# A change to a kernel

A Trainium2 kernel in raw Bass. Each change is traced through the code before it is run; then its result is given, and at the end why.

## The inputs

From the reference program:

~~~python
kernel_name = 'mk_gnn_ffn_d2_gnn_r8_e70db1'
~~~

The reference program's inputs, by name, type and shape:

~~~text
x: float32 [6250, 256]
src: int32 [206250]
dst: int32 [206250]
edge_type_500: int32 [206250]
L0_gnn_W1: float32 [256, 256]
L0_gnn_W2: float32 [256, 256]
L0_gnn_b: float32 [256]
L0_ffn_weight: float32 [256, 256]
L0_ffn_bias: float32 [256]
L1_gnn_relation_emb: float32 [500, 256]
L1_gnn_msg_w: float32 [4, 64, 64]
L1_gnn_msg_b: float32 [4, 64]
L1_gnn_upd_w: float32 [4, 64, 64]
L1_gnn_upd_b: float32 [4, 64]
L1_gnn_gate_w: float32 [1, 256]
L1_gnn_gate_b: float32 [1]
L1_ffn_attention_mask: float32 [8, 1, 1, 512]
L1_ffn_wr: float32 [256, 1]
L1_ffn_br: float32 [1]
L1_ffn_w1: float32 [256, 1024]
L1_ffn_b1: float32 [1024]
L1_ffn_w2: float32 [1024, 256]
L1_ffn_b2: float32 [256]
~~~

## The kernel

This version passes the check below. Parts that the changes do not touch are left out, as marked.

~~~python
import concourse.bass as bass
from concourse import mybir
from contextlib import ExitStack
F32 = mybir.dt.float32
BF16 = mybir.dt.bfloat16
F16 = mybir.dt.float16
I32 = mybir.dt.int32
ALU = mybir.AluOpType
ACT = mybir.ActivationFunctionType
AX = mybir.AxisListType.X
P = 128
N = 6250
D = 256
E = 206250
R = 500
H = 1024
NB = -(-N // P)
TAIL = N - (NB - 1) * P
TILES = -(-E // P)
SC = -(-(TILES + NB) // P)
SLOTS = SC * P
FULLC = E // (P * P)
RESTT = (E - FULLC * P * P) // P
RESTE = E - FULLC * P * P - RESTT * P
W = 260
DW = D + 1
PAD_SRC = NB * P - 1
PAD_DST = 1 << 13
HT = H // P
FI = NB // 2 + 1
RING = 16
LEAD = 2
RK = 4
RP = R // RK
REL = RING // 2
HALF = REL // 2
IT = SLOTS // RING
HG = 16
TOP = N // 2 - 1
BITS = 31
EPS = 1e-5
SK = 4
U = 7
G = 8
class Chain:
    def __init__(self, eng, sem):
        self.eng, self.sem, self.base, self.n = eng, sem, 0, 0
    def __call__(self, ins):
        self.n += 1
        ins.then_inc(self.sem, 1)
        self.eng.wait_ge(self.sem, self.base + self.n)
    def issue(self, ins):
        self.n += 1
        ins.then_inc(self.sem, 1)
        return self.base + self.n
    def need(self, mark):
        self.eng.wait_ge(self.sem, mark)
    def enter(self, step, per):
        self.start, self.per = (self.base, self.n), per
        self.base, self.n = self.start[0] + self.start[1] + step * per, 0
    def leave(self, steps):
        assert self.n == self.per, (self.n, self.per)
        self.base, self.n = self.start[0] + self.start[1] + steps * self.per, 0
def program(nc, x, src, dst, etype, w1_0, w2_0, b_0, wf, bf, rel, msg_w, msg_b, upd_w, upd_b,
            gate_w, gate_b, wr, br, w1, b1, w2, b2, out):
    ctx = ExitStack()
    with ctx:
        def sb(name, shape, dt=F32):
            return ctx.enter_context(nc.sbuf_tensor(name, shape, dt))
        def sem(name):
            return ctx.enter_context(nc.semaphore(name))
        edges_d = nc.dram_tensor("edges_d", (SLOTS, 3 * P), I32).ap()
        t1_d = nc.dram_tensor("t1_d", (NB * P, W), F32).ap()
        t2_d = nc.dram_tensor("t2_d", (NB * P, W), F32).ap()
        types_d = nc.dram_tensor("types_d", (SLOTS, P), F16).ap()
        rel_d = nc.dram_tensor("rel_d", (2 * IT, P, HALF * DW), F32).ap()
        relw_d = nc.dram_tensor("relw_d", (R, DW), F32).ap()
        acc_d = nc.dram_tensor("acc_d", (NB * P, W), F32).ap()
        X = sb("X", [P, NB, D])
        accf = sb("accf", [P, NB * W])
        work = sb("work", [P, RING * W + REL * DW + RING * P // 2 + RK * REL * P // 2])
        srci = sb("srci", [P, SLOTS + RING], I32)
        dstf = sb("dstf", [P, SLOTS])
        brow = sb("brow", [1, SLOTS], I32)
        idxs = sb("idxs", [P, RING], I32)
        sel = sb("sel", [P, 4, P])
        acc = accf[:, :].rearrange("p (b w) -> p b w", w=W)
        gath = work[:, 0:RING * W].rearrange("p (k w) -> p k w", w=W)
# ... lines 89 to 112 left out
        hlo = srci[:, :].bitcast(BF16)[:, 0:SLOTS]
        hhi = srci[:, :].bitcast(BF16)[:, SLOTS:2 * SLOTS]
        lo_i = slot_f[:, :, 0:P].bitcast(I32)
        hi_i = dstf[:, :].bitcast(I32).rearrange("p (c e) -> p c e", e=P)
        o = 2 * H
        f1 = work[:, 0:o].rearrange("p (t n) -> p t n", t=2)
        f2 = work[:, o:o + HT * D].rearrange("p (t n) -> p t n", t=HT)
        o += HT * D
        hid = work[:, o:o + 2 * HT * 2 * P].rearrange("p (r t n) -> p r t n", r=2, t=HT)
        relb = sb("relb", [P, 3, RK, DW + 1], BF16)
        tid = sb("tid", [P, RK])
        gw = sb("gw", [P, D])
        gprod = sb("gprod", [P, 2, D])
        gb = sb("gb", [P, 1])
        glog = sb("glog", [P, RK])
        ident = sb("ident", [P, P])
        ones = sb("ones", [P, P])
        iof = sb("iof", [P, P])
        iob = sb("iob", [P, P], BF16)
        zb = sb("zb", [P, P], BF16)
        pidx = sb("pidx", [P, SC])
# ... lines 134 to 141 left out
        zts = sb("zts", [P, 2, 2 * D])
# ... lines 143 to 146 left out
        sm0 = sb("sm0", [P, NB])
        sm1 = sb("sm1", [P, NB])
# ... lines 149 to 175 left out
        b1s = sb("b1s", [P, HT])
        b2s = sb("b2s", [P, D])
        tri = sb("tri", [P, P])
        valid = sb("valid", [P, NB])
        score = sb("score", [P, NB])
        keyed = sb("keyed", [P, NB])
        flag = sb("flag", [P, NB])
        tie = sb("tie", [P, NB])
        pick = sb("pick", [P, NB])
        shift = sb("shift", [P, BITS], I32)
        bit = sb("bit", [P, BITS], I32)
        bitf = sb("bitf", [P, BITS])
        found = sb("found", [P, 1], I32)
        trial = sb("trial", [P, 1], I32)
        step = sb("step", [P, 1], I32)
        hits = sb("hits", [P, 1])
        sign = sb("sign", [P, 1])
        want = sb("want", [P, 1])
        thr = sb("thr", [P, 1])
        need = sb("need", [P, 1])
        def bank(name):
            return ctx.enter_context(nc.psum_tensor(name, [P, 512], F32))
        psE = ctx.enter_context(nc.psum_tensor("psE", [P, 4, 512], F32))
        psT = ctx.enter_context(nc.psum_tensor("psT", [P, 2, 512], F32))
        psY = ctx.enter_context(nc.psum_tensor("psY", [P, 2, 512], F32))
# ... lines 201 to 258 left out
        s_hits = sem("s_hits")
        s_total = sem("s_total")
        s_fz = sem("s_fz")
        s_ftp = sem("s_ftp")
        s_fts = sem("s_fts")
        s_hp = sem("s_hp")
        s_hs = sem("s_hs")
        s_fy = sem("s_fy")
        s_fc = sem("s_fc")
        s_fo = sem("s_fo")
        s_out = sem("s_out")
        s_prv = sem("s_prv")
        s_relw = sem("s_relw")
        s_relwd = sem("s_relwd")
        s_uzero = sem("s_uzero")
        s_uacc = sem("s_uacc")
        s_uload = [sem(f"s_uload{k}") for k in range(SK)]
        s_urows = [sem(f"s_urows{k}") for k in range(SK)]
        s_uold = [sem(f"s_uold{k}") for k in range(SK)]
        s_uput = [sem(f"s_uput{k}") for k in range(SK)]
# ... lines 279 to 288 left out
        def _(sp):
# ... lines 290 to 300 left out
            sp.dma_start(X[:, 0:NB - 1, :], x[0:(NB - 1) * P, :].rearrange("(b p) d -> p b d", p=P)).then_inc(s_x, 16)
            sp.dma_start(X[0:TAIL, NB - 1, :], x[(NB - 1) * P:N, :]).then_inc(s_x, 16)
            sp.wait_ge(s_raw, 16 * 9)
            sp.dma_start(src_t, raw[:, :, :]).then_inc(s_ed, 16)
            sp.dma_start(prv[1:P, :].bitcast(I32), raw[0:P - 1, :, 2 * P - 1],
                         allow_slow_non_contiguous=True).then_inc(s_prv, 16)
            sp.dma_start(prv[0:1, 1:SC].bitcast(I32), raw[P - 1:P, 0:SC - 1, 2 * P - 1],
                         allow_slow_non_contiguous=True).then_inc(s_prv, 16)
            sp.dma_start(w1s[:, :, :], w1_0.rearrange("(t p) n -> p t n", p=P)).then_inc(s_w, 16)
            sp.dma_start(w2s[:, :, :], w2_0.rearrange("(t p) n -> p t n", p=P)).then_inc(s_w, 16)
# ... lines 311 to 316 left out
            for t, a in ((b0s, b_0), (bfs, bf)):
                sp.dma_start(t[:, :], a.rearrange("(o d) -> o d", o=1).broadcast_to([P, D])).then_inc(s_w, 16)
            sp.dma_start(b2s[:, :], b2.rearrange("(o d) -> o d", o=1).broadcast_to([P, D])).then_inc(s_w, 16)
            sp.dma_start(wrs[:, :], wr.rearrange("d o -> o d").broadcast_to([P, D])).then_inc(s_w, 16)
            sp.dma_start(brs[:, :], br.rearrange("(o d) -> o d", o=1).broadcast_to([P, 1])).then_inc(s_w, 16)
            sp.dma_start(b1s[:, :], b1.rearrange("(t p) -> p t", p=P), allow_slow_non_contiguous=True).then_inc(s_w, 16)
            for t, a in ((mbs, msg_b), (ubs, upd_b)):
# ... lines 324 to 333 left out
            def table(layer, dram):
                for c in range(NB // 7):
                    sp.wait_ge(s_trow, layer * NB + 7 * (c + 1))
                    sp.dma_start(dram.rearrange("(b p) w -> p b w", p=P)[:, 7 * c:7 * c + 7, :],
                                 acc[:, 7 * c:7 * c + 7, :]).then_inc(s_td, 16)
            def load_types(p, i, h):
                sp.wait_ge(s_oht, p * 2 * IT + 2 * i + h + 1)
                sp.dma_start(types_w[0:RP, h, :], types_d[bass.ds(RING * i + REL * h, REL), :].rearrange(
                    "(o s) e -> o (s e)", o=1).broadcast_to([RP, REL * P])).then_inc(s_tb[h], 16)
            def store_rows(i, h):
                sp.wait_ge(s_relc, 4 + REL * i + HALF * h + HALF)
                sp.dma_start(rel_d[bass.ds(2 * i + h, 1), :, :].rearrange("o p w -> (o p) w"),
                             relg[:, h, :, :].rearrange("p k w -> p (k w)")).then_inc(s_rst[h], 16)
            def stored(i, h):
                sp.wait_ge(s_rst[h], 16 * i + 16)
                sp.sem_inc(s_rfree, 1)
            def load_rows(i, h):
                sp.wait_ge(s_prod, RING * i + REL * h)
                sp.dma_start(relg[:, h, :, :].rearrange("p k w -> p (k w)"),
                             rel_d[bass.ds(2 * i + h, 1), :, :].rearrange("o p w -> (o p) w")).then_inc(s_rl[h], 16)
            def unordered(layer):
                sp.load(any_drop, unsorted[0:1, 0:1])
                with sp.If_ne(any_drop, 0):
                    sp.wait_ge(s_uzero, layer + 1)
                    sp.dma_start(acc_d.rearrange("(b p) w -> p b w", p=P), acc[:, :, :]).then_inc(s_uacc, 16)
                    sp.wait_ge(s_uacc, 32 * layer + 16)
                    with sp.Fori(0, SLOTS // SK) as i:
                        for k in range(SK):
                            t = SK * i + k
                            edge = edges_d[bass.ds(t, 1), :]
                            sp.dma_start(u_edge, edge.rearrange("o (n e) -> (o e) n", e=P),
                                         allow_slow_non_contiguous=True).then_inc(s_uload[k], 16)
                            sp.dma_start(u_dst, edge[:, P:2 * P].broadcast_to([P, P])).then_inc(s_uload[k], 16)
                            sp.wait_ge(s_uput[k], 16 * (layer * (SLOTS // SK) + i) + 16)
                            sp.sem_inc(s_utile, 1)
                    sp.dma_start(acc[:, :, :], acc_d.rearrange("(b p) w -> p b w", p=P)).then_inc(s_uacc, 16)
                    sp.wait_ge(s_uacc, 32 * layer + 32)
            any_drop = sp.alloc_register("any_drop_sp")
# ... lines 372 to 400 left out
                load_types(1, i + 1, 0)
                load_rows(i + 1, 0)
                load_types(1, i + 1, 1)
                load_rows(i + 1, 1)
            unordered(1)
            sp.wait_ge(s_add, 2 * SLOTS + 4)
            sp.wait_ge(s_oht, 2 * 2 * IT + 2)
            sp.dma_start(f1, w1.rearrange("(t p) n -> p t n", p=P)).then_inc(s_fw, 16)
            sp.dma_start(f2, w2.rearrange("(t p) n -> p t n", p=P)).then_inc(s_fw, 16)
            for c in range(NB // 7):
                sp.wait_ge(s_fo, 2 + 7 * (c + 1))
                b0, full = 7 * c, min(7 * c + 7, NB - 1)
                sp.dma_start(out[b0 * P:full * P, :].rearrange("(b p) d -> p b d", p=P), acc[:, b0:full, 0:D]).then_inc(s_out, 16)
            sp.dma_start(out[(NB - 1) * P:N, :], acc[0:TAIL, NB - 1, 0:D]).then_inc(s_out, 16)
            sp.wait_ge(s_out, 16 * (NB // 7 + 1))
        @block.gpsimd
        def _(pool):
            pool.memset(ident[:, :], 0.0).then_inc(s_pool, 1)
            pool.memset(ones[:, :], 1.0).then_inc(s_const, 1)
            pool.iota(iof[:, :], [[1, P]], base=0, channel_multiplier=0, allow_small_or_imprecise_dtypes=True).then_inc(s_const, 1)
            pool.iota(iob[:, :], [[1, P]], base=0, channel_multiplier=0, allow_small_or_imprecise_dtypes=True).then_inc(s_const, 1)
            pool.iota(pidx[:, :], [[P, SC]], base=0, channel_multiplier=1, allow_small_or_imprecise_dtypes=True).then_inc(s_const, 1)
            pool.memset(zb[:, :], 0.0).then_inc(s_const, 1)
            pool.memset(tri[:, :], 1.0).then_inc(s_pool, 1)
            pool.iota(valid[:, :], [[P, NB]], base=0, channel_multiplier=1, allow_small_or_imprecise_dtypes=True).then_inc(s_const, 1)
            pool.iota(shift[:, :], [[-1, BITS]], base=BITS - 1, channel_multiplier=0).then_inc(s_const, 1)
            pool.iota(tid[:, :], [[RP, RK]], base=0, channel_multiplier=1, allow_small_or_imprecise_dtypes=True).then_inc(s_const, 1)
            pool.wait_ge(s_pool, 2)
            pool.affine_select(out=tri[:, :], in_=tri[:, :], compare_op=ALU.is_gt, fill=0.0, base=0,
# ... lines 430 to 434 left out
            for c in range(SC):
                pool.indirect_dma_start(slot_i[:, c, :], None, edges_d,
                                        bass.IndirectOffsetOnAxis(ap=tpi[:, c:c + 1], axis=0)).then_inc(s_slot, 16)
            pool.wait_ge(s_cvf, SC)
            pool.tensor_tensor(slot_f[:, :, 2 * P:3 * P], slot_f[:, :, 2 * P:3 * P],
                               bp128[:, :].unsqueeze(2).broadcast_to([P, SC, P]), ALU.subtract).then_inc(s_cv, 1)
            pool.wait_ge(s_hl, 1)
            with pool.Fori(0, SLOTS // HG // 2) as i:
                for r in range(2):
                    n = 2 * i + r
                    pool.wait_ge(s_ohh, n + 1)
                    pool.tensor_tensor(dist[:, r, :, :], hhi[:, bass.ds(HG * n, HG)].unsqueeze(2).broadcast_to([P, HG, NB]),
                                       iob[:, 0:NB].unsqueeze(1).broadcast_to([P, HG, NB]), ALU.subtract).then_inc(s_dist, 1)
            def gathers(i, layer, table):
                first = layer * SLOTS
                for k in range(RING):
                    if k % 8 == 0:
                        pool.wait_ge(s_idx, layer * (2 * IT + 2) + k // 8 + 1 + 2 * i)
                    pool.wait_ge(s_mm, first + k + 1 + RING * i)
                    pool.sem_inc(s_turn, 1)
                    pool.wait_ge(s_td, 16 * (NB // 7) * (1 + layer))
                    pool.indirect_dma_start(gath[:, k, :], None, table, bass.IndirectOffsetOnAxis(
                        ap=idxs[:, k:k + 1], axis=0)).then_inc(s_g[k], 16)
            any_drop = pool.alloc_register("any_drop_pool")
            def unordered(layer, table):
                pool.load(any_drop, unsorted[0:1, 0:1])
                with pool.If_ne(any_drop, 0):
                    with pool.Fori(0, SLOTS // SK) as i:
                        for k in range(SK):
                            n = layer * (SLOTS // SK) + i
                            pool.wait_ge(s_uload[k], 32 * n + 32)
                            pool.sem_inc(s_turn, 1)
                            pool.wait_ge(s_td, 16 * (NB // 7) * (1 + layer))
                            pool.indirect_dma_start(u_rows, None, table, bass.IndirectOffsetOnAxis(
                                ap=u_edge[:, 0:1], axis=0)).then_inc(s_urows[k], 16)
                            if layer == 1:
                                pool.wait_ge(s_relwd, 16)
                                pool.indirect_dma_start(u_rel[:, 0:DW], None, relw_d, bass.IndirectOffsetOnAxis(
                                    ap=u_edge[:, 2:3], axis=0)).then_inc(s_urows[k], 16)
                            pool.wait_ge(s_uto, layer * SLOTS + SK * i + k + 1)
                            pool.sem_inc(s_turn, 1)
                            pool.wait_ge(s_uacc, 32 * layer + 16)
                            pool.indirect_dma_start(u_old, None, acc_d, bass.IndirectOffsetOnAxis(
                                ap=u_edge[:, 1:2], axis=0)).then_inc(s_uold[k], 16)
                            pool.wait_ge(s_uadd, layer * SLOTS + SK * i + k + 1)
                            pool.sem_inc(s_turn, 1)
                            pool.wait_ge(s_uacc, 32 * layer + 16)
                            pool.indirect_dma_start(acc_d, bass.IndirectOffsetOnAxis(ap=u_edge[:, 1:2], axis=0),
                                                    u_old, None).then_inc(s_uput[k], 16)
            with pool.Fori(0, IT) as i:
                gathers(i, 0, t1_d)
            unordered(0, t1_d)
            with pool.Fori(0, IT) as i:
                gathers(i, 1, t2_d)
            unordered(1, t2_d)
        @block.tensor
        def _(pe):
            pe.sem_inc(s_hmm, 2)
            pe.sem_inc(s_st, 2)
            pe.sem_inc(s_mm, RING)
            pe.sem_inc(s_rel, REL)
            pe.sem_inc(s_ztp, 2)
            pe.sem_inc(s_y, 2)
            pe.sem_inc(s_ftp, 2)
            pe.sem_inc(s_fy, 2)
# ... lines 500 to 507 left out
            pe.wait_ge(s_cnt, 1)
            nc.tensor.matmul(psY[:, 1, 0:NB + 1], ones[:, :], cnt[:, :], start=True, stop=True).then_inc(s_lo, 1)
            pe.wait_ge(s_tp, 1)
            nc.tensor.transpose(psE[0:SC, 3, 0:P], bp[:, :], ident[:, :]).then_inc(s_bt, 1)
            nc.tensor.matmul(psY[:, 0, 0:NB], zb[:, :], zb[:, 0:NB], start=True, stop=False)
            with pe.Fori(0, SLOTS // HG // 2) as i:
                for r in range(2):
# ... lines 515 to 519 left out
                    ins.then_inc(s_hmm, 1)
            nc.tensor.matmul(psY[:, 0, 0:NB], zb[:, :], zb[:, 0:NB], start=False, stop=True).then_inc(s_hist, 1)
            pe.wait_ge(s_cv, 1)
            for c in range(SC):
# ... lines 524 to 565 left out
            def unordered(layer):
                pe.load(any_drop, unsorted[0:1, 0:1])
                with pe.If_ne(any_drop, 0):
                    with pe.Fori(0, SLOTS // SK) as i:
                        for k in range(SK):
                            n = layer * SLOTS + SK * i + k
                            pe.wait_ge(s_usel, n + 1)
                            if layer == 0:
                                pe.wait_ge(s_urows[k], 16 * i + 16)
                            else:
                                pe.wait_ge(s_uprod, SK * i + k + 1)
                            nc.tensor.matmul(psE[:, 0, 0:DW], sel[:, 0, :], u_rows[:, 0:DW],
                                             start=True, stop=True).then_inc(s_umm, 1)
            def dense(stage, nk, weights):
                first = stage * NB
                def turn(n, par, gap=1):
                    pe.wait_ge(s_z, n + 3)
                    pe.wait_ge(s_zts, n + gap)
                    for t in range(nk):
                        ins = nc.tensor.transpose(psT[:, par, t * P:t * P + P], zst[:, par, t * P:t * P + P], ident[:, :])
                    ins.then_inc(s_ztp, 1)
                def product(n, par, gap=1):
                    pe.wait_ge(s_zts, n + 3)
                    pe.wait_ge(s_yo, n + gap)
                    for t in range(nk):
                        ins = nc.tensor.matmul(psY[:, par, 0:D], zts[:, par, t * P:t * P + P], weights(t),
                                               start=(t == 0), stop=(t == nk - 1))
                    ins.then_inc(s_y, 1)
# ... lines 594 to 613 left out
            pe.wait_ge(s_zts, 2 * NB + 2)
            pe.wait_ge(s_yo, 2 * NB + 2)
            edge_pass(1)
            unordered(1)
            dense(2, 2, lambda t: wt[:, 1, t, :])
            dense(3, 2, lambda t: wt[:, 2, t, :])
            with pe.Fori(0, BITS + 2) as i:
                pe.wait_ge(s_hits, i + 1)
                nc.tensor.matmul(psE[:, 0, 0:1], ones[:, :], hits[:, :], start=True, stop=True).then_inc(s_total, 1)
            pe.wait_ge(s_hits, BITS + 3)
            nc.tensor.matmul(psE[:, 1, 0:NB], tri[:, :], tie[:, :], start=True, stop=True)
            nc.tensor.matmul(psE[:, 2, 0:NB], ones[:, :], tie[:, :], start=True, stop=True).then_inc(s_total, 1)
            def turn(m, par, blocks=2):
                pe.wait_ge(s_fz, m + 3)
                pe.wait_ge(s_fts, m + 1)
                for t in range(2):
                    for q in range(blocks):
                        ins = nc.tensor.transpose(psT[:, par, (2 * t + q) * P:(2 * t + q) * P + P],
                                                  zst[:, par, q * D + t * P:q * D + t * P + P], ident[:, :])
                ins.then_inc(s_ftp, 1)
            def feed(m, par, blocks=2):
                w = blocks * P
                pe.wait_ge(s_fts, m + 3)
                for ht in range(HT):
                    pe.wait_ge(s_hs, HT * m + ht + 1)
                    for t in range(2):
                        ins = nc.tensor.matmul(psE[:, ht % 4, 0:w], f1[:, t, ht * P:ht * P + P],
                                               zts[:, par, 2 * t * P:2 * t * P + w], start=(t == 0), stop=(t == 1))
                    ins.then_inc(s_hp, 1)
                for q in range(blocks):
                    pe.wait_ge(s_fc, 2 * m + q + 1)
                    for ht in range(HT):
                        pe.wait_ge(s_hs, HT * m + ht + 5)
                        ins = nc.tensor.matmul(psY[:, q, 0:D], hid[:, par, ht, q * P:q * P + P], f2[:, ht, :],
                                               start=(ht == 0), stop=(ht == HT - 1))
                    ins.then_inc(s_fy, 1)
            pe.wait_ge(s_fw, 32)
            turn(0, 0)
# ... lines 652 to 656 left out
            turn(FI - 2, 1)
            feed(FI - 3, 0)
            turn(FI - 1, 0, 1)
            feed(FI - 2, 1)
            feed(FI - 1, 0, 1)
        @block.scalar
        def _(act):
            act.sem_inc(s_sc, 2)
            act.sem_inc(s_zts, 2)
            act.sem_inc(s_fts, 2)
            act.sem_inc(s_hs, 4)
            act.sem_inc(s_relc, 4)
            act.sem_inc(s_ohh, 2)
            act.wait_ge(s_const, 10)
            act.wait_ge(s_sq, 1)
            nc.scalar.activation(glog[0:RP, :], glog[0:RP, :], ACT.Sigmoid, bias=gb[0:RP, :]).then_inc(s_sqd, 1)
            act.wait_ge(s_slot, 16 * SC)
            act.wait_ge(s_hl, 1)
            for c in range(SC):
                nc.scalar.copy(slot_f[:, c, P:3 * P], slot_i[:, c, 0:2 * P]).then_inc(s_cvf, 1)
            nc.scalar.copy(types_h, slot_i[:, :, 2 * P:3 * P]).then_inc(s_typ, 1)
            with act.Fori(0, SLOTS // HG // 2) as i:
                for r in range(2):
# ... lines 680 to 688 left out
            for c in range(SC):
                act.wait_ge(s_st, c + 3)
                nc.scalar.copy(srci[:, bass.ts(c, P)], psT[:, c % 2, 0:P])
                nc.scalar.copy(dstf[:, bass.ts(c, P)], psT[:, c % 2, P:2 * P]).then_inc(s_sc, 1)
            act.wait_ge(s_sq, 2)
            nc.scalar.activation(degu[:, :], degu[:, :], ACT.Sqrt).then_inc(s_sqd, 1)
            act.wait_ge(s_sq, 3)
            nc.scalar.activation(rstd[:, :], rstd[:, :], ACT.Sqrt).then_inc(s_sqd, 1)
            def edge_pass(layer):
                def indices(i, h):
                    act.wait_ge(s_mm, layer * SLOTS + 8 * h + 8 + RING * i)
                    nc.scalar.copy(idxs[:, 8 * h:8 * h + 8], srci[:, bass.ds(RING * i + 8 * h, 8)]).then_inc(s_idx, 1)
                indices(0, 0)
                indices(0, 1)
                with act.Fori(0, IT) as i:
                    for h in range(2):
                        if layer == 0:
                            act.wait_ge(s_rfree, 2 * i + h + 1)
                            for j in range(HALF):
                                m = REL * i + HALF * h + j
                                act.wait_ge(s_rel, REL + m + 1)
                                nc.scalar.copy(relg[:, h, j, :], psR[j][:, 0:DW]).then_inc(s_relc, 1)
                        indices(i + 1, h)
            def dense(stage, nk):
                def copy(n, par, gap=1):
                    act.wait_ge(s_ztp, n + 3)
                    act.wait_ge(s_y, n + gap)
                    nc.scalar.copy(zts[:, par, 0:nk * P], psT[:, par, 0:nk * P]).then_inc(s_zts, 1)
                copy(stage * NB, 0, gap=2)
                with act.Fori(0, (NB - 1) // G) as i:
                    for k in range(G):
                        copy(stage * NB + 1 + G * i + k, (k + 1) % 2)
# ... lines 721 to 730 left out
            act.wait_ge(s_sq, 7)
            nc.scalar.activation(rstd[:, :], rstd[:, :], ACT.Sqrt).then_inc(s_sqd, 1)
            edge_pass(1)
            dense(2, 2)
            dense(3, 2)
            act.wait_ge(s_sq, 8)
            nc.scalar.activation(rstd[:, :], rstd[:, :], ACT.Sqrt).then_inc(s_sqd, 1)
            def feed(m, par, blocks=2):
                w = blocks * P
                act.wait_ge(s_ftp, m + 3)
                act.wait_ge(s_fy, 2 * m + 1)
                nc.scalar.copy(zts[:, par, :].rearrange("p (t n) -> p t n", t=2)[:, :, 0:w],
                               psT[:, par, :].rearrange("p (t n) -> p t n", t=2)[:, :, 0:w]).then_inc(s_fts, 1)
                for ht in range(HT):
                    act.wait_ge(s_hp, HT * m + ht + 1)
                    nc.scalar.activation(hid[:, par, ht, 0:w], psE[:, ht % 4, 0:w], ACT.Gelu_apprx_tanh,
                                         bias=b1s[:, ht:ht + 1]).then_inc(s_hs, 1)
            with act.Fori(0, FI // 2) as i:
                feed(2 * i, 0)
                feed(2 * i + 1, 1)
            feed(FI - 1, 0, 1)
        @block.vector
        def _(dve):
# ... lines 754 to 757 left out
            def root(t, ahead):
                roots[0] += 1
                ahead.then_inc(s_sq, 1)
                dve.wait_ge(s_sqd, roots[0] + 1)
                link(v.reciprocal(t, t))
            dve.sem_inc(s_add, 4)
            dve.sem_inc(s_z, 2)
            dve.sem_inc(s_yo, 2)
            dve.sem_inc(s_fz, 2)
            dve.sem_inc(s_fo, 2)
            dve.sem_inc(s_fc, 2)
            dve.sem_inc(s_oht, 2)
            dve.sem_inc(s_prod, 8)
            v.memset(X[:, NB - 1, :], 0.0)
            v.memset(raw[:, FULLC, 0:P], PAD_SRC)
            v.memset(raw[:, FULLC, P:2 * P], PAD_DST)
            v.memset(raw[:, FULLC, 2 * P:3 * P], 0).then_inc(s_pad, 1)
            dve.wait_ge(s_w, 16 * (3 + 32 + 8))
            for m in (1, 2):
# ... lines 777 to 795 left out
            link(ins)
            v.memset(prv[0:1, 0:1].bitcast(I32), 0).then_inc(s_relw, 1)
            for part in range(3):
                link(v.tensor_copy(relb[0:q, part, :, 0:DW], rel_sb[0:q, :, :]))
# ... lines 800 to 803 left out
            dve.wait_ge(s_wt, 1)
            v.tensor_copy(wt[:, :, :, :].rearrange("p m t i -> p m (t i)"), psE[:, 0:3, :]).then_inc(s_wc, 1)
            def moments():
                link(v.tensor_tensor(sm0[:, :], st[:, :, 1], st[:, :, 4], ALU.add))
                link(v.tensor_scalar(mean[:, :], sm0[:, :], 0.5, None, ALU.mult))
                link(v.tensor_tensor(sm0[:, :], st[:, :, 1], st[:, :, 4], ALU.subtract))
                link(v.tensor_tensor(sm0[:, :], sm0[:, :], sm0[:, :], ALU.mult))
                link(v.tensor_tensor(sm1[:, :], st[:, :, 2], st[:, :, 5], ALU.add))
                link(v.tensor_scalar(sm1[:, :], sm1[:, :], 1.0 / D, EPS, ALU.mult, ALU.add))
                root(rstd[:, :], v.scalar_tensor_tensor(rstd[:, :], sm0[:, :], 0.25, sm1[:, :], ALU.mult, ALU.add))
            def normed(out, b):
                return v.tensor_scalar(out, X[:, b, :], mean[:, bass.ds(b, 1)], rstd[:, bass.ds(b, 1)],
                                       ALU.subtract, ALU.mult)
# ... lines 817 to 875 left out
                def one_hots(i, h):
                    dve.wait_ge(s_tb[h], 16 * (layer * IT + i + 1))
                    dve.wait_ge(s_rel, layer * REL * IT + REL * i + HALF * h + HALF)
                    for t in range(RK):
                        ins = v.tensor_scalar(oht[0:RP, h, t, :, :], types[0:RP, h, layer, :, :], tid[0:RP, t:t + 1],
                                              None, ALU.is_equal)
                    ins.then_inc(s_oht, 1)
# ... lines 883 to 920 left out
            def unordered(layer):
                dve.load(any_drop, unsorted[0:1, 0:1])
                with dve.If_ne(any_drop, 0):
                    v.memset(accf[:, :], 0.0).then_inc(s_uzero, 1)
                    with dve.Fori(0, SLOTS // SK) as i:
                        for k in range(SK):
                            n = layer * SLOTS + SK * i + k
                            dve.wait_ge(s_uload[k], 32 * (layer * (SLOTS // SK) + i) + 32)
                            v.tensor_copy(u_dstf, u_dst)
                            v.tensor_copy(u_own, u_edge[:, 1:2]).then_inc(s_uown, 1)
                            dve.wait_ge(s_uown, n + 1)
                            v.tensor_scalar(u_edge[:, 1:2], u_edge[:, 1:2], PAD_SRC, None, ALU.min).then_inc(s_uto, 1)
                            v.tensor_scalar(sel[:, 0, :], u_dstf, u_own, None, ALU.is_equal).then_inc(s_usel, 1)
                            if layer == 1:
                                dve.wait_ge(s_urows[k], 16 * (SLOTS // SK) + 32 * i + 32)
                                v.tensor_tensor(u_rows[:, 0:DW], u_rows[:, 0:DW], u_rel[:, 0:DW],
                                                ALU.mult).then_inc(s_uprod, 1)
                            dve.wait_ge(s_uold[k], 16 * (layer * (SLOTS // SK) + i) + 16)
                            dve.wait_ge(s_umm, n + 1)
                            v.tensor_tensor(u_old[:, 0:DW], u_old[:, 0:DW], psE[:, 0, 0:DW], ALU.add).then_inc(s_uadd, 1)
                    dve.wait_ge(s_uacc, 32 * layer + 32)
# ... lines 942 to 961 left out
            def freed(stage, j):
                dve.wait_ge(s_ztp, stage * NB + j + 1)
            def product(stage, j):
                dve.wait_ge(s_y, stage * NB + j + 3)
            def taken(stage, j):
                dve.wait_ge(s_yo, stage * NB + j + 3)
            def settle():
                link(v.memset(glog[:, 0:1], 0.0))
            def rows0(j, r):
                deg_j = degu[:, bass.ds(j, 1)]
                v.scalar_tensor_tensor(zst[:, r, 0:D], acc[:, j, 0:D], deg_j, tmp[:, r, :], ALU.mult, ALU.add)
                v.scalar_tensor_tensor(zst[:, r, D:2 * D], acc[:, j, 0:D], deg_j, tmp[:, r, :],
                                       ALU.mult, ALU.mult).then_inc(s_z, 1)
            def squares(j):
                v.scalar_tensor_tensor(sqj[:, :], acc[:, j, 0:D], 1.0, acc[:, j, 0:D], ALU.mult, ALU.mult,
                                       accum_out=ssq[:, bass.ds(j, 1)])
# ... lines 978 to 1014 left out
            def rows1(j, r):
                normed(zst[:, r, 0:D], j).then_inc(s_z, 1)
            def moments_of(j):
                v.bn_stats(st[:, j, :], X[:, j, :])
            def step1(j, r, first=False, left=G):
                if left > 1:
                    freed(1, j + 2)
                    rows1(j + 2, r)
                product(1, j)
                v.tensor_tensor(gprod[:, r, :], psY[:, r, 0:D], bfs[:, :], ALU.add).then_inc(s_yo, 1)
                taken(1, j)
                v.tensor_tensor(X[:, j, :], X[:, j, :], gprod[:, r, :], ALU.add)
                if not first:
                    moments_of(j - 1)
# ... lines 1029 to 1035 left out
            with dve.Fori(0, NB // U) as i:
                for k in range(U):
                    b = U * i + k
                    v.tensor_scalar(acc[:, b, 0:D], X[:, b, :], mean[:, bass.ds(b, 1)], rdeg[:, bass.ds(b, 1)],
                                    ALU.subtract, ALU.mult).then_inc(s_trow, 1)
            dve.wait_ge(s_td, 2 * 16 * (NB // 7))
            v.memset(accf[:, :], 0.0).then_inc(s_zero, 1)
            dve.wait_ge(s_zero, 2)
            edge_pass(1)
            dve.wait_ge(s_add, 2 * SLOTS + 4)
            unordered(1)
            def rows2(j, r):
                v.tensor_copy(zst[:, r, 0:D], acc[:, j, 0:D]).then_inc(s_z, 1)
            def step2(j, r, first=False, left=G):
                if left > 1:
                    freed(2, j + 2)
                    rows2(j + 2, r)
                normed(tmp[:, r, :], j)
                product(2, j)
                v.scalar_tensor_tensor(gprod[:, r, :], mbs[:, :], acc[:, j, D:DW], psY[:, r, 0:D],
                                       ALU.mult, ALU.add).then_inc(s_yo, 1)
                taken(2, j)
                v.scalar_tensor_tensor(acc[:, j, 0:D], gprod[:, r, :], inq[:, bass.ds(j, 1)], tmp[:, r, :],
                                       ALU.mult, ALU.add)
            sweep(2, rows2, step2)
            settle()
            def step3(j, r, first=False, left=G):
                if left > 1:
                    freed(3, j + 2)
                    rows2(j + 2, r)
                product(3, j)
                v.tensor_tensor(gprod[:, r, :], psY[:, r, 0:D], ubs[:, :], ALU.add).then_inc(s_yo, 1)
                taken(3, j)
                xj = X[:, j, :].rearrange("p (c a) -> p c a", a=4)
                v.tensor_tensor(xj, xj, gprod[:, r, :].rearrange("p (a c) -> p c a", a=4), ALU.add)
                if not first:
                    moments_of(j - 1)
# ... lines 1073 to 1080 left out
                    ins = normed(acc[:, U * i + k, 0:D], U * i + k)
                link(ins)
                for k in range(U):
                    v.scalar_tensor_tensor((junk if k < 4 else junk2)[:, k % 4, :], acc[:, U * i + k, 0:D], 1.0, wrs[:, :],
                                           ALU.mult, ALU.mult, accum_out=score[:, bass.ds(U * i + k, 1)])
                link.leave(NB // U)
            settle()
            link(v.tensor_scalar(valid[:, :], valid[:, :], float(N), None, ALU.is_lt))
            link(v.tensor_scalar(score[:, :], score[:, :], brs[:, :], None, ALU.add))
            v.memset(trial[:, :], 1)
            v.memset(found[:, :], 0)
            link(v.memset(thr[:, :], 0.0))
            link(v.tensor_tensor(bit[:, :], trial[:, :].broadcast_to([P, BITS]), shift[:, :], ALU.logical_shift_left))
            link(v.tensor_copy(bitf[:, :], bit[:, :]))
            v.scalar_tensor_tensor(flag[:, :], score[:, :], thr[:, :], valid[:, :], ALU.is_ge, ALU.mult,
                                   accum_out=hits[:, :]).then_inc(s_hits, 1)
            dve.wait_ge(s_total, 1)
            link(v.tensor_scalar(need[:, :], psE[:, 0, 0:1], float(TOP), None, ALU.is_ge))
            v.tensor_scalar(sign[:, :], need[:, :], 2.0, -1.0, ALU.mult, ALU.add)
            link(v.tensor_scalar(want[:, :], need[:, :], float(2 * TOP - N - 1), float(N - TOP + 1), ALU.mult, ALU.add))
            link(v.tensor_scalar(keyed[:, :], score[:, :], sign[:, :], None, ALU.mult))
            with dve.Fori(0, BITS) as i:
                link.enter(i, 3)
                link(v.tensor_tensor(trial[:, :], found[:, :], bit[:, bass.ds(i, 1)], ALU.bitwise_or))
                v.scalar_tensor_tensor(flag[:, :], keyed[:, :], trial[:, :].bitcast(F32), valid[:, :], ALU.is_ge, ALU.mult,
                                       accum_out=hits[:, :]).then_inc(s_hits, 1)
                dve.wait_ge(s_total, i + 2)
                link(v.scalar_tensor_tensor(step[:, :], psE[:, 0, 0:1], want[:, :], bitf[:, bass.ds(i, 1)],
                                            ALU.is_ge, ALU.mult))
# ... lines 1110 to 1112 left out
            v.scalar_tensor_tensor(pick[:, :], score[:, :], thr[:, :], valid[:, :], ALU.is_gt, ALU.mult,
                                   accum_out=hits[:, :]).then_inc(s_hits, 1)
            dve.wait_ge(s_total, BITS + 2)
            v.tensor_scalar(need[:, :], psE[:, 0, 0:1], -1.0, float(TOP), ALU.mult, ALU.add)
            v.scalar_tensor_tensor(tie[:, :], score[:, :], thr[:, :], valid[:, :], ALU.is_equal, ALU.mult).then_inc(s_hits, 1)
            dve.wait_ge(s_total, BITS + 3)
            link(v.tensor_copy(sm0[:, :], psE[:, 2, 0:NB]))
            link(v.tensor_tensor_scan(sm1[:, :], ones[:, 0:NB], sm0[:, :], 0.0, ALU.mult, ALU.add))
            link(v.tensor_tensor(sm1[:, :], sm1[:, :], sm0[:, :], ALU.subtract))
            link(v.tensor_tensor(sm1[:, :], sm1[:, :], psE[:, 1, 0:NB], ALU.add))
            link(v.scalar_tensor_tensor(sm1[:, :], sm1[:, :], need[:, :], tie[:, :], ALU.is_lt, ALU.mult))
            link(v.tensor_tensor(pick[:, :], pick[:, :], sm1[:, :], ALU.add))
            link(v.tensor_tensor(pick[:, :], pick[:, :], score[:, :], ALU.mult))
            def rows(m, r, blocks=2):
                dve.wait_ge(s_ftp, m + 1)
                v.tensor_copy(zst[:, r, 0:blocks * D].rearrange("p (q d) -> p q d", d=D),
                              acc[:, bass.ds(2 * m, blocks), 0:D]).then_inc(s_fz, 1)
            def finish(m, blocks=2):
                for q in range(blocks):
                    dve.wait_ge(s_fy, 2 * m + q + 3)
                    v.tensor_tensor(gprod[:, q, :], psY[:, q, 0:D], b2s[:, :], ALU.add).then_inc(s_fc, 1)
                dve.wait_ge(s_fc, 2 * m + blocks + 2)
                for q in range(blocks):
                    b = 2 * m + q
                    ins = v.scalar_tensor_tensor(gprod[:, q, :], gprod[:, q, :], pick[:, bass.ds(b, 1)], X[:, b, :],
                                                 ALU.mult, ALU.add)
                link(ins)
                for q in range(blocks):
                    b = 2 * m + q
                    v.tensor_tensor(acc[:, b, 0:D], gprod[:, q, :], acc[:, b, 0:D], ALU.add).then_inc(s_fo, 1)
                dve.wait_ge(s_fo, 2 * m + blocks + 2)
            rows(0, 0)
            with dve.Fori(0, FI // 2 - 1) as i:
                link.enter(i, 2)
                rows(2 * i + 1, 1)
                finish(2 * i)
                rows(2 * i + 2, 0)
                finish(2 * i + 1)
                link.leave(FI // 2 - 1)
            rows(FI - 2, 1)
            finish(FI - 3)
            rows(FI - 1, 0, 1)
            finish(FI - 2)
            finish(FI - 1, 1)
_INS = ['x', 'src', 'dst', 'edge_type_500', 'L0_gnn_W1', 'L0_gnn_W2', 'L0_gnn_b', 'L0_ffn_weight', 'L0_ffn_bias',
        'L1_gnn_relation_emb', 'L1_gnn_msg_w', 'L1_gnn_msg_b', 'L1_gnn_upd_w', 'L1_gnn_upd_b', 'L1_gnn_gate_w',
        'L1_gnn_gate_b', 'L1_ffn_wr', 'L1_ffn_br', 'L1_ffn_w1', 'L1_ffn_b1', 'L1_ffn_w2', 'L1_ffn_b2']
def kernel(**inputs):
    import numpy as _np
    import concourse.bacc as _bacc
    from concourse.bass_utils import run_bass_kernel_spmd as _run
    nc = _bacc.Bacc("TRN2", target_bir_lowering=False, num_devices=1)
    arrays, args = {}, []
    for name in _INS:
        a = _np.ascontiguousarray(inputs[name])
        arrays[f"in_{name}"] = a
        args.append(nc.dram_tensor(f"in_{name}", a.shape, mybir.dt.from_np(a.dtype), kind="ExternalInput").ap())
    args.append(nc.dram_tensor("out_0", (N, D), F32, kind="ExternalOutput").ap())
# ... lines 1171 to 1174 left out
~~~

## The check

Each version is built for the chip and then run in the instruction-level simulator with its race detector on. The run must end, and the outputs must be finite and agree with the reference within bounds. A version can fail by a data race, a semaphore race, a deadlock, NaN or inf, wrong values, a read of memory that it has not written, or a refusal by the build. The simulator fills memory that was never written with NaN and refuses most reads of bytes that still belong to an earlier tile.

## Change 1, to the kernel above

~~~diff
--- before.py
+++ after.py
@@ -27,7 +27,6 @@
 PAD_SRC = NB * P - 1
 PAD_DST = 1 << 13
 HT = H // P
-FI = NB // 2 + 1
 RING = 16
 LEAD = 2
 RK = 4
@@ -37,6 +36,10 @@
 IT = SLOTS // RING
 HG = 16
 TOP = N // 2 - 1
+CB = -(-TOP // P)
+CTAIL = TOP - (CB - 1) * P
+FI = CB // 2 + 1
+OUT_OF_REACH = 1 << 13
 BITS = 31
 EPS = 1e-5
 SK = 4
@@ -76,6 +79,7 @@
         rel_d = nc.dram_tensor("rel_d", (2 * IT, P, HALF * DW), F32).ap()
         relw_d = nc.dram_tensor("relw_d", (R, DW), F32).ap()
         acc_d = nc.dram_tensor("acc_d", (NB * P, W), F32).ap()
+        h_d = nc.dram_tensor("h_d", (NB * P, W), F32).ap()
         X = sb("X", [P, NB, D])
         accf = sb("accf", [P, NB * W])
         work = sb("work", [P, RING * W + REL * DW + RING * P // 2 + RK * REL * P // 2])
@@ -119,6 +123,14 @@
         f2 = work[:, o:o + HT * D].rearrange("p (t n) -> p t n", t=HT)
         o += HT * D
         hid = work[:, o:o + 2 * HT * 2 * P].rearrange("p (r t n) -> p r t n", r=2, t=HT)
+        o = 2 * H + HT * D
+        place_lo = work[:, o:o + NB * P // 2].bitcast(BF16).rearrange("p (b l) -> p b l", l=P)
+        o += NB * P // 2
+        place_w = work[:, o:o + NB * CB].bitcast(BF16).rearrange("p (b q h) -> p b q h", q=2, h=CB)
+        o += NB * CB
+        place_hi = work[:, o:o + NB * CB // 2 + 1].bitcast(BF16)[:, 0:NB * CB].rearrange("p (b h) -> p b h", h=CB)
+        hg = accf[:, 0:CB * W].rearrange("p (c w) -> p c w", w=W)
+        base = X[:, 0:CB, :]
         relb = sb("relb", [P, 3, RK, DW + 1], BF16)
         tid = sb("tid", [P, RK])
         gw = sb("gw", [P, D])
@@ -182,6 +194,10 @@
         flag = sb("flag", [P, NB])
         tie = sb("tie", [P, NB])
         pick = sb("pick", [P, NB])
+        place = sb("place", [P, NB], I32)
+        part_i = sb("part_i", [P, 2, NB], I32)
+        part_b = sb("part_b", [P, 2, NB], BF16)
+        picked = sb("picked", [P, CB], I32)
         shift = sb("shift", [P, BITS], I32)
         bit = sb("bit", [P, BITS], I32)
         bitf = sb("bitf", [P, BITS])
@@ -266,6 +282,15 @@
         s_fy = sem("s_fy")
         s_fc = sem("s_fc")
         s_fo = sem("s_fo")
+        s_hrow = sem("s_hrow")
+        s_hd = sem("s_hd")
+        s_xh = sem("s_xh")
+        s_place = sem("s_place")
+        s_list = sem("s_list")
+        s_picked = sem("s_picked")
+        s_h = [sem(f"s_h{k}") for k in range(4)]
+        s_base = sem("s_base")
+        s_put = sem("s_put")
         s_out = sem("s_out")
         s_prv = sem("s_prv")
         s_relw = sem("s_relw")
@@ -407,12 +432,15 @@
             sp.wait_ge(s_oht, 2 * 2 * IT + 2)
             sp.dma_start(f1, w1.rearrange("(t p) n -> p t n", p=P)).then_inc(s_fw, 16)
             sp.dma_start(f2, w2.rearrange("(t p) n -> p t n", p=P)).then_inc(s_fw, 16)
+            sp.wait_ge(s_hrow, 1)
+            sp.dma_start(h_d.rearrange("(b p) w -> p b w", p=P), acc[:, :, :]).then_inc(s_hd, 16)
             for c in range(NB // 7):
-                sp.wait_ge(s_fo, 2 + 7 * (c + 1))
+                sp.wait_ge(s_xh, c + 1)
                 b0, full = 7 * c, min(7 * c + 7, NB - 1)
-                sp.dma_start(out[b0 * P:full * P, :].rearrange("(b p) d -> p b d", p=P), acc[:, b0:full, 0:D]).then_inc(s_out, 16)
-            sp.dma_start(out[(NB - 1) * P:N, :], acc[0:TAIL, NB - 1, 0:D]).then_inc(s_out, 16)
+                sp.dma_start(out[b0 * P:full * P, :].rearrange("(b p) d -> p b d", p=P), X[:, b0:full, :]).then_inc(s_out, 16)
+            sp.dma_start(out[(NB - 1) * P:N, :], X[0:TAIL, NB - 1, :]).then_inc(s_out, 16)
             sp.wait_ge(s_out, 16 * (NB // 7 + 1))
+            sp.wait_ge(s_put, 16 * CB)
         @block.gpsimd
         def _(pool):
             pool.memset(ident[:, :], 0.0).then_inc(s_pool, 1)
@@ -487,6 +515,24 @@
             with pool.Fori(0, IT) as i:
                 gathers(i, 1, t2_d)
             unordered(1, t2_d)
+            pool.wait_ge(s_hrow, 1)
+            for c in range(NB // 7):
+                pool.tensor_tensor(X[:, 7 * c:7 * c + 7, :], X[:, 7 * c:7 * c + 7, :], acc[:, 7 * c:7 * c + 7, 0:D],
+                                   ALU.add).then_inc(s_xh, 1)
+            pool.wait_ge(s_picked, 1)
+            pool.wait_ge(s_hd, 16)
+            for c in range(CB):
+                pool.indirect_dma_start(hg[:, c, :], None, h_d, bass.IndirectOffsetOnAxis(
+                    ap=picked[:, c:c + 1], axis=0)).then_inc(s_h[c % 4], 16)
+            pool.wait_ge(s_out, 16 * (NB // 7 + 1))
+            for c in range(CB):
+                pool.indirect_dma_start(base[:, c, :], None, out, bass.IndirectOffsetOnAxis(
+                    ap=picked[:, c:c + 1], axis=0)).then_inc(s_base, 16)
+            for c in range(CB):
+                rows = P if c < CB - 1 else CTAIL
+                pool.wait_ge(s_fo, c + 3)
+                pool.indirect_dma_start(out, bass.IndirectOffsetOnAxis(ap=picked[0:rows, c:c + 1], axis=0),
+                                        base[0:rows, c, :], None).then_inc(s_put, 16)
         @block.tensor
         def _(pe):
             pe.sem_inc(s_hmm, 2)
@@ -620,9 +666,16 @@
             with pe.Fori(0, BITS + 2) as i:
                 pe.wait_ge(s_hits, i + 1)
                 nc.tensor.matmul(psE[:, 0, 0:1], ones[:, :], hits[:, :], start=True, stop=True).then_inc(s_total, 1)
-            pe.wait_ge(s_hits, BITS + 3)
-            nc.tensor.matmul(psE[:, 1, 0:NB], tri[:, :], tie[:, :], start=True, stop=True)
-            nc.tensor.matmul(psE[:, 2, 0:NB], ones[:, :], tie[:, :], start=True, stop=True).then_inc(s_total, 1)
+            for n, marks in enumerate((tie, pick)):
+                pe.wait_ge(s_hits, BITS + 3 + n)
+                nc.tensor.matmul(psE[:, 1, 0:NB], tri[:, :], marks[:, :], start=True, stop=True)
+                nc.tensor.matmul(psE[:, 2, 0:NB], ones[:, :], marks[:, :], start=True, stop=True).then_inc(s_total, 1)
+            pe.wait_ge(s_place, 1)
+            for b in range(NB):
+                ins = nc.tensor.matmul(psE[:, 3, 0:2 * CB], place_lo[:, b, :],
+                                       place_w[:, b, :, :].rearrange("p q h -> p (q h)"),
+                                       start=(b == 0), stop=(b == NB - 1))
+            ins.then_inc(s_list, 1)
             def turn(m, par, blocks=2):
                 pe.wait_ge(s_fz, m + 3)
                 pe.wait_ge(s_fts, m + 1)
@@ -663,7 +716,6 @@
         def _(act):
             act.sem_inc(s_sc, 2)
             act.sem_inc(s_zts, 2)
-            act.sem_inc(s_fts, 2)
             act.sem_inc(s_hs, 4)
             act.sem_inc(s_relc, 4)
             act.sem_inc(s_ohh, 2)
@@ -737,10 +789,6 @@
             nc.scalar.activation(rstd[:, :], rstd[:, :], ACT.Sqrt).then_inc(s_sqd, 1)
             def feed(m, par, blocks=2):
                 w = blocks * P
-                act.wait_ge(s_ftp, m + 3)
-                act.wait_ge(s_fy, 2 * m + 1)
-                nc.scalar.copy(zts[:, par, :].rearrange("p (t n) -> p t n", t=2)[:, :, 0:w],
-                               psT[:, par, :].rearrange("p (t n) -> p t n", t=2)[:, :, 0:w]).then_inc(s_fts, 1)
                 for ht in range(HT):
                     act.wait_ge(s_hp, HT * m + ht + 1)
                     nc.scalar.activation(hid[:, par, ht, 0:w], psE[:, ht % 4, 0:w], ACT.Gelu_apprx_tanh,
@@ -764,6 +812,7 @@
             dve.sem_inc(s_z, 2)
             dve.sem_inc(s_yo, 2)
             dve.sem_inc(s_fz, 2)
+            dve.sem_inc(s_fts, 2)
             dve.sem_inc(s_fo, 2)
             dve.sem_inc(s_fc, 2)
             dve.sem_inc(s_oht, 2)
@@ -1087,6 +1136,7 @@
             settle()
             link(v.tensor_scalar(valid[:, :], valid[:, :], float(N), None, ALU.is_lt))
             link(v.tensor_scalar(score[:, :], score[:, :], brs[:, :], None, ALU.add))
+            v.tensor_copy(acc[:, :, D], score[:, :]).then_inc(s_hrow, 1)
             v.memset(trial[:, :], 1)
             v.memset(found[:, :], 0)
             link(v.memset(thr[:, :], 0.0))
@@ -1121,37 +1171,62 @@
             link(v.tensor_tensor(sm1[:, :], sm1[:, :], sm0[:, :], ALU.subtract))
             link(v.tensor_tensor(sm1[:, :], sm1[:, :], psE[:, 1, 0:NB], ALU.add))
             link(v.scalar_tensor_tensor(sm1[:, :], sm1[:, :], need[:, :], tie[:, :], ALU.is_lt, ALU.mult))
-            link(v.tensor_tensor(pick[:, :], pick[:, :], sm1[:, :], ALU.add))
-            link(v.tensor_tensor(pick[:, :], pick[:, :], score[:, :], ALU.mult))
-            def rows(m, r, blocks=2):
+            v.tensor_tensor(pick[:, :], pick[:, :], sm1[:, :], ALU.add).then_inc(s_hits, 1)
+            dve.wait_ge(s_total, BITS + 4)
+            link(v.tensor_copy(sm0[:, :], psE[:, 2, 0:NB]))
+            link(v.tensor_tensor_scan(sm1[:, :], ones[:, 0:NB], sm0[:, :], 0.0, ALU.mult, ALU.add))
+            link(v.tensor_tensor(sm1[:, :], sm1[:, :], sm0[:, :], ALU.subtract))
+            link(v.tensor_tensor(sm1[:, :], sm1[:, :], psE[:, 1, 0:NB], ALU.add))
+            link(v.scalar_tensor_tensor(sm1[:, :], pick[:, :], float(-OUT_OF_REACH), sm1[:, :], ALU.mult, ALU.add))
+            link(v.tensor_scalar(place[:, :], sm1[:, :], float(OUT_OF_REACH), None, ALU.add))
+            v.tensor_scalar(part_i[:, 0, :], place[:, :], P - 1, None, ALU.bitwise_and)
+            link(v.tensor_scalar(part_i[:, 1, :], place[:, :], 7, None, ALU.logical_shift_right))
+            link(v.tensor_copy(part_b[:, :, :], part_i[:, :, :]))
+            link(v.tensor_tensor(place_hi, part_b[:, 1, :].unsqueeze(2).broadcast_to([P, NB, CB]),
+                                 iob[:, 0:CB].unsqueeze(1).broadcast_to([P, NB, CB]), ALU.is_equal))
+            v.tensor_scalar(place_w[:, :, 0, :], place_hi, pidx[:, 0:1], None, ALU.mult)
+            v.tensor_tensor(place_w[:, :, 1, :], place_hi, iob[:, 0:NB].unsqueeze(2).broadcast_to([P, NB, CB]), ALU.mult)
+            v.tensor_tensor(place_lo, part_b[:, 0, :].unsqueeze(2).broadcast_to([P, NB, P]),
+                            iob[:, :].unsqueeze(1).broadcast_to([P, NB, P]), ALU.is_equal).then_inc(s_place, 1)
+            dve.wait_ge(s_list, 1)
+            link(v.tensor_scalar(sm0[:, 0:CB], psE[:, 3, CB:2 * CB], float(P), None, ALU.mult))
+            v.tensor_tensor(picked[:, :], sm0[:, 0:CB], psE[:, 3, 0:CB], ALU.add).then_inc(s_picked, 1)
+            def rows(m, r, i, blocks=2):
+                for q in range(blocks):
+                    dve.wait_ge(s_h[2 * r + q], 16 * i + 16)
                 dve.wait_ge(s_ftp, m + 1)
                 v.tensor_copy(zst[:, r, 0:blocks * D].rearrange("p (q d) -> p q d", d=D),
-                              acc[:, bass.ds(2 * m, blocks), 0:D]).then_inc(s_fz, 1)
+                              hg[:, bass.ds(2 * m, blocks), 0:D]).then_inc(s_fz, 1)
+            def turned(m, r, blocks=2):
+                dve.wait_ge(s_ftp, m + 3)
+                dve.wait_ge(s_fy, 2 * m + 1)
+                w = blocks * P
+                v.tensor_copy(zts[:, r, :].rearrange("p (t n) -> p t n", t=2)[:, :, 0:w],
+                              psT[:, r, :].rearrange("p (t n) -> p t n", t=2)[:, :, 0:w]).then_inc(s_fts, 1)
             def finish(m, blocks=2):
                 for q in range(blocks):
                     dve.wait_ge(s_fy, 2 * m + q + 3)
                     v.tensor_tensor(gprod[:, q, :], psY[:, q, 0:D], b2s[:, :], ALU.add).then_inc(s_fc, 1)
-                dve.wait_ge(s_fc, 2 * m + blocks + 2)
-                for q in range(blocks):
-                    b = 2 * m + q
-                    ins = v.scalar_tensor_tensor(gprod[:, q, :], gprod[:, q, :], pick[:, bass.ds(b, 1)], X[:, b, :],
-                                                 ALU.mult, ALU.add)
-                link(ins)
-                for q in range(blocks):
-                    b = 2 * m + q
-                    v.tensor_tensor(acc[:, b, 0:D], gprod[:, q, :], acc[:, b, 0:D], ALU.add).then_inc(s_fo, 1)
+                    c = 2 * m + q
+                    dve.wait_ge(s_fc, c + 3)
+                    v.scalar_tensor_tensor(base[:, c, :], gprod[:, q, :], hg[:, c, D:DW], base[:, c, :],
+                                           ALU.mult, ALU.add).then_inc(s_fo, 1)
                 dve.wait_ge(s_fo, 2 * m + blocks + 2)
-            rows(0, 0)
+            rows(0, 0, 0)
+            turned(0, 0)
+            rows(1, 1, 0)
+            dve.wait_ge(s_base, 16 * CB)
             with dve.Fori(0, FI // 2 - 1) as i:
-                link.enter(i, 2)
-                rows(2 * i + 1, 1)
+                turned(2 * i + 1, 1)
+                rows(2 * i + 2, 0, i + 1)
                 finish(2 * i)
-                rows(2 * i + 2, 0)
+                turned(2 * i + 2, 0)
+                rows(2 * i + 3, 1, i + 1)
                 finish(2 * i + 1)
-                link.leave(FI // 2 - 1)
-            rows(FI - 2, 1)
+            turned(FI - 2, 1)
+            rows(FI - 1, 0, FI // 2, 1)
             finish(FI - 3)
-            rows(FI - 1, 0, 1)
+            turned(FI - 1, 0, 1)
             finish(FI - 2)
             finish(FI - 1, 1)
 _INS = ['x', 'src', 'dst', 'edge_type_500', 'L0_gnn_W1', 'L0_gnn_W2', 'L0_gnn_b', 'L0_ffn_weight', 'L0_ffn_bias',
~~~

### Trace

1. Hunks in order.
 - Constants: CB, CTAIL, FI from CB, OUT_OF_REACH = 8192.
 - New DRAM h_d; views place_lo, place_w, place_hi on `work`; hg on accf; base on X.
 - SBUF place, part_i, part_b, picked; semaphores s_hrow, s_hd, s_xh, s_place, s_list, s_picked, s_h[4], s_base, s_put.
 - SP: stores acc to h_d, X to out, then waits s_put.
 - Pool: X += acc, gathers hg, gathers base from out, scatters base to out.
 - PE: second tie/pick count, placement matmul in psE bank 3.
 - ACT: loses the psT to zts copy; DVE gains it as `turned`, with the s_fts credit.
 - DVE: s_hrow, pick positions, picked, new rows/finish loop.

2. Numbers. N=6250: NB=49, TAIL=106. TOP=3124: CB=25, CTAIL=3124-3072=52, FI=13. TILES=1612, SC=ceil(1661/128)=13, SLOTS=1664, IT=104. REL=8, RK=4.

3. `work` size: 16·260=4160, plus 8·257=2056, plus 1024, plus 4·8·64=2048; 9288 words. f1 is 0..2048, f2 2048..4096, hid 4096..8192. New views start at o=2048+2048=4096: place_lo 49·64=3136 to 7232; place_w 49·25=1225 to 8457; place_hi 612+1=613 words to 9070. This fits. place_hi takes 1225 of 1226 BF16 elements.

4. Do the place views collide with hid or with earlier users of work? ACT writes hid only after s_hp, which PE increments in feed, after the list matmul in PE order; PE's feed waits s_fts, reached by DVE `turned`, which follows `dve.wait_ge(s_list, 1)`. Ordered. The old users (gath, relation rows, one-hots, types) ended before `sp.wait_ge(s_add, 2 * SLOTS + 4)`; the DVE itself produced those s_add counts, and waits `dve.wait_ge(s_add, 2 * SLOTS + 4)`. SP's load_rows for trip i+1 = IT would prefetch into relg; the last lines show `load_types(1, i + 1, 1)` and `load_rows(i + 1, 1)` after a partly omitted loop, whose bounds are not printed. f1/f2 occupy words below 4096, inside gath; types and one-hots occupy the upper range. `sp.wait_ge(s_oht, 2 * 2 * IT + 2)` shows every one-hot of both passes is issued. The one-hots are read by PE's relation matmuls, whose results feed products that s_add depends on in pass 1, with pass-0 types going through the stored rel. By the time of the placement, PE has run dense(2) and dense(3), after its edge pass, and DVE has waited s_total from after those. Matmul order closes the one-hot reads.

5. SBUF space: new tiles are place 196 B, part_i 392, part_b 196, picked 100: 884 B. The total cannot be formed from omitted lines, and the growth is small.

6. s_hrow: `v.tensor_copy(acc[:, :, D], score[:, :]).then_inc(s_hrow, 1)`. score was written under `link`, so visible. The acc 0:D writes come from normed, followed by `link(ins)` per trip, also complete. acc columns D+1..W-1 of h_d rows: accf was memset whole. Column D of acc was earlier read by step2, long done. Does h_d's store wait? `sp.wait_ge(s_hrow, 1)`. One semaphore, one increment. The DVE increment on completion comes after earlier linked instructions. Good.

7. Pool adds X += acc after s_hrow: X reads by DVE (normed, moments) finished before link. Is the score's `junk` or wrs involved? Not X. Is X read by DVE afterwards before finish? No; `base[:, c, :]` is read after s_base. Operands are SBUF float32. PAD rows of X: memset 0, finite later.
 s_xh: Pool increments 1 per chunk; SP waits c+1. Count by a single engine in order; increments on later chunks cannot overtake an earlier one for the whole instruction, since each core runs the chunks in order. Chunk 6 covers blocks 42..48, b0=42, full=48; the tail row reads X[0:106,48], done with chunk 6. Out row order: 7 stores plus one tail: s_out 16·8 = `16 * (NB // 7 + 1)`=128. Correct.

8. hg overwrites accf[0:6500 words] while SP reads acc to h_d and Pool reads acc: `pool.wait_ge(s_hd, 16)` covers the store. Pool's own read of acc by tensor_tensor, then indirect DMA into hg: is Pool's add known complete? SP's waits on s_xh are not Pool's. Pool waits only s_picked, s_hd. Neither is posted after the adds. Question: is an indirect DMA issued on Pool ordered after Pool's earlier tensor_tensor that reads acc? The Trainium skill's GPSIMD page says consecutive Pool instructions are not a barrier between Q7 cores and that a wait on the producer's semaphore is needed. The DMA writes hg[:, c, :] = accf words 260c..., which chunks 0..3 of the adds read (acc blocks 0..24). The only wait between is `pool.wait_ge(s_picked, 1)` and `pool.wait_ge(s_hd, 16)`; s_picked depends on DVE, PE, no s_xh; s_hd depends on s_hrow only. In the kernel text, same-engine hazards through a DMA were guarded with `pool.sem_inc(s_turn, 1)` and explicit waits. So the WAR between the Pool add's read of acc blocks 0..24 and the DMA write to hg has no wait.

9. Correction on certainty: does a Pool DMA count as program-ordered after a prior Pool compute instruction? Pool's queue is strict FIFO and the software DGE generates descriptors on Q7 cores 0 and 1, so those two cores have finished their share of the adds, while the page grants no such order for cores 2..7. Elsewhere, existing Pool code offers `affine_select` after `pool.wait_ge(s_pool, 2)`, showing that same-engine dependence is semaphored there. Whether the simulator's detector treats a Pool-issued DMA as ordered after Pool's compute completion is not stated. Time also matters: a race detector judges order, not time. The existing order before the first gather, by contrast, goes through semaphores in every printed pair.

10. Base gather: `pool.wait_ge(s_out, 128)` implies every store ended, hence s_xh=7 reached, hence adds completed; X is overwritten safely. The scatter follows `pool.wait_ge(s_fo, c + 3)`. Scatter c versus later base gathers: DVE waits `s_base, 16 * CB`=400 before any finish, so all gathers from out have landed. Distinct rows are picked, so scatters do not overlap. CTAIL=52 rows in the last; picked in the other 76 rows of column 24 is 0 (no place): row 0 gathered, harmless.

11. PE marks: hits BITS+3=34, then 35; the tie count is the BITS+3 increment, pick the next. s_total goes 33, 34, 35; DVE waits BITS+2, +3, +4 match. psE banks 1, 2 rewritten for pick after DVE reads of the tie results: linked before the pick increment. s_list uses bank 3; K columns 50 at 0:2CB.

12. Place values: pick·(-8192)+count+8192. Picked: 0..3123. Unpicked: 8192+count, up to 11316; >>7 gives ≥64, over 25. BF16 holds 64..88 and 0..127 exactly. place_w q=0: pidx[:,0] partition; q=1: block; row = 128·b+p. Sums have one term, exact. `iob[:, 0:NB].unsqueeze(2)` is legal. The int32 bitwise ops are on int operands.

13. FFN sequence: FI=13, loop 6-1=5 trips. turned(1..10), rows(2..11), finish(0..9); then turned(11), rows(12), finish(10), turned(12), finish(11), finish(12). s_h per r: rows(2i+2,0,i+1) waits 16(i+1)+16; r=0 uses c%4 0,1; m=12: c=24, s_h[0], 16·6+16=112: c=0,4,...,24 is 7 gathers=112. Several gathers of one parity may be in flight on one s_h: c=0 and c=4 share s_h[0], so 16 can be met by mixed engine increments. The Trainium skill's DMA page names this: two DMAs in flight sharing a semaphore can fill the count before the first lands. All 25 gathers are issued with no wait between, so `dve.wait_ge(s_h[2 * r + q], 16 * i + 16)` at i=0 can be met by increments of c=0 and c=4.

14. In passing code the s_g[k] and s_uload[k] arrays give one semaphore per slot, each reused only after consumption; s_td and s_w are shared but waited only at totals. So this partial wait on concurrent increments is new: values 16..96 of s_h are waited while later increments are in flight. That is a wait that different increments can meet.

15. Remaining: s_fts credit moved to DVE, one writer; PE turn waits s_fts m+1, psT freed. turned waits s_fy 2m+1: with finish order, zts reuse is covered. No deadlock: turned(1) needs s_fy 3, i.e. feed(0) q=0, which follows turn(1) needing rows(1), issued before.

16. Weighing: the math, capacities and progress hold. Two ordering faults remain: partial waits on s_h shared by concurrent gathers (step 13), certain on every schedule as an ambiguous wait, and the accf write-after-read (step 8), dependent on how Pool order is treated. The gathers are reached before the s_h waits, but the Pool order may count; the ambiguous semaphore is the stronger. Forecast: semaphore race, data race second.

Verdict before the run: it fails with a semaphore race (chance of passing: 24 in 100).

### Result

The version failed with a data race.

~~~text
RaceCondition: Single-core race (core 0)
WRITE(accf) without proper synchronization with prior op READ(accf) which is Pool instruction #3464, but this WRITE is only synchronized with Pool instructions through #135. The current op is SDMA packets on SWDGE queue 0 (qPoolDynamic) engines 0,1,2,3,4,5,6,7,8,9,10,11,12,13,14,15 (#3341 on engine 0).
Prior Instruction I-1071 :  PL TensorTensor wait:S[s_hrow]>=1 out=[dt.float32@X_set:[[12544, 128], [1, 1792]]] in=[dt.float32@X_set:[[12544, 128], [1, 1792]], dt.float32@accf_set:[[12740, 128], [260, 7], [1, 256]]] op=AluOpType.add  update:S[s_xh]++1
Current Instruction I-1082 :  PL DMACopy out=[dt.float32@accf_set:[[12740, 128], [1, 260]]] in=[dt.float32@h_d_set:[[260, 6272], [1, 260]], dt.int32@picked_set:[[25, 128], [1, 1]], R[Pool_last_index_1080]] queue=qPoolDynamic mode=Copy oob_is_err=True cce_op=AluOpType.bypass single_packet=False ant_dge_precooked=False  update:S[s_h0]+=16
~~~

## Trying a fix

Step 8 found it: Pool #3464, the add reading `accf`, is unordered with the gather writing `hg`; Pool's own clock reaches only #135. Pool must wait for all seven `s_xh` counts. Step 13's shared `s_h` is mended too: each gather awaits its predecessor on that semaphore.

~~~diff
--- before.py
+++ after.py
@@ -522,5 +522,8 @@
             pool.wait_ge(s_picked, 1)
             pool.wait_ge(s_hd, 16)
+            pool.wait_ge(s_xh, NB // 7)
             for c in range(CB):
+                if c >= 4:
+                    pool.wait_ge(s_h[c % 4], 16 * (c // 4))
                 pool.indirect_dma_start(hg[:, c, :], None, h_d, bass.IndirectOffsetOnAxis(
                     ap=picked[:, c:c + 1], axis=0)).then_inc(s_h[c % 4], 16)
~~~

The seven adds raise `s_xh` to 7 without help, so the new wait ends and orders every gather after their reads. Gather c then starts only after the 16 * (c // 4) earlier counts on its semaphore, so the DVE's partial waits count only landed gathers; four stay in flight, with no cycle. The remaining risk is the scatters into `out`, many in flight over distinct rows, which no earlier run has reached. Chance of passing: 77 in 100.

The patched version passed the check.

The run confirms that no race remains on `accf` in the simulator; the patched version was not run on a chip. The patch cures the fault. That Pool must wait for all seven counts is stricter than needed: `hg` covers blocks 0 to 24, which the first four adds read, so by the code `s_xh` at 4 would do (not run). At most four gathers into `hg` are in flight. The `s_h` wait was not tested alone.

## Why change 1 failed

The deciding rule, as the message shows, is that for the race detector program order on Pool does not bring completion; a wait on the earlier instruction's semaphore does. Before the change, the Pool block ended with `unordered(1, t2_d)`, so neither the adds nor the gathers into `hg` existed.

For `s_h`, an uncounted increment is safe when ordered after the wait or after the counted increments. Gathers c and c + 4 had neither order; the wait before each gather supplies the second.

The score search before `s_picked` gives the adds time but no order.

The trace in hindsight. Step 8 found this exact pair. Step 16 then ranked it second: "the ambiguous semaphore is the stronger". Step 9 rightly found that the page grants no order for cores 2 to 7 and cited `pool.wait_ge(s_pool, 2)` before `affine_select`; it left open only how the detector treats Pool order, and step 16 let that doubt decide. Step 8's remark on `s_turn` is not borne out: `pool.sem_inc(s_turn, 1)` holds nothing back, and the waits after it, on `s_td` and `s_uacc`, are for DMAs that SP issued.

Step 16 itself states that the gathers are reached before the `s_h` waits, yet set that aside: the unordered write is met at the first gather, before any `dve.wait_ge(s_h[2 * r + q], 16 * i + 16)` can end. The missing wait needed no particular schedule.

The `s_h` fault of steps 13 and 14 follows from the code, but no run shows it.

To carry over. When a Pool-issued DMA overwrites bytes that an earlier Pool compute instruction reads or writes, or reads bytes that it writes, look for an explicit drain, or for a wait on that instruction's semaphore or on a count that can be reached only after it, as `s_out` here is reached only after `s_xh`. If none of these stands before the DMA, rank that race ahead of faults in later waits.
